# A change to a kernel

A Trainium2 kernel in Tile. Each change is traced through the code before it is run; then its result is given, and at the end why.

## The inputs

From the reference program:

~~~python
kernel_name = 'mk_adj_preln_d2_adj_512_f6270d'
def setup_inputs(seed: int = 0):
    np.random.seed(seed)
    _w = jnp.asarray
    def _rec_inputs():
        import jax
        import jax.numpy as jnp
        _gk = jax.random.key(seed)
        x = -0.0002928 + 1 * jax.random.normal(jax.random.fold_in(_gk, 1), (4096, 512), jnp.float32)
        _a = jax.random.bernoulli(jax.random.fold_in(_gk, 2), 0.00390625, (4096, 4096))
        _a = jnp.logical_or(_a, jnp.swapaxes(_a, -1, -2))
        _a = jnp.logical_or(_a, jnp.eye(4096, dtype=bool))
        _af = _a.astype(jnp.float32)
        _af = _af * jax.random.uniform(jax.random.fold_in(_gk, 3), (4096, 4096), jnp.float32, 0.05, 1)
        adj = _af
        return x, adj
    x, adj = _rec_inputs()
    def _L0_gnn_setup():
        import jax, jax.numpy as jnp
        import numpy as np
        N = 8192
        DIN = 512
        DOUT = 512
        key = jax.random.key(seed)
        k1, k2, k3 = jax.random.split(key, 3)
        x = jax.random.normal(k1, (N, DIN), dtype=jnp.float32)
        adj = jax.random.uniform(k2, (N, N), dtype=jnp.float32)
        W = jax.random.normal(k3, (DIN, DOUT), dtype=jnp.float32) * (1.0 / np.sqrt(DIN))
        b = jnp.zeros((DOUT,), dtype=jnp.float32)
        return {'x': x, 'adj': adj, 'W': W, 'b': b}
    _L0_gnn_all = _L0_gnn_setup()
    _L0_gnn_in = {k: v for k, v in _L0_gnn_all.items() if k in ('W', 'b', )}
    del _L0_gnn_all
    def _L1_gnn_setup():
        import jax, jax.numpy as jnp
        import numpy as np
        ALPHA = 0.2
        NEG_INF = -1000000000000.0
        key = jax.random.key(seed)
        k1, k2, k3, k4, k5 = jax.random.split(key, 5)
        N, F = (4096, 512)
        inp = jax.random.normal(k1, (N, F), dtype=jnp.float32)
        adj = jax.random.randint(k2, (N, N), 0, 2).astype(jnp.float32)
        W = jax.random.normal(k3, (F, F), dtype=jnp.float32) * (1.414 / np.sqrt(F))
        a = jax.random.normal(k4, (2 * F, 1), dtype=jnp.float32) * 0.05
        wtrans = jax.random.normal(k5, (2 * F, F), dtype=jnp.float32) * (1.414 / np.sqrt(1.5 * F))
        return {'inp': inp, 'adj': adj, 'W': W, 'a': a, 'wtrans': wtrans}
    _L1_gnn_all = _L1_gnn_setup()
    _L1_gnn_in = {k: v for k, v in _L1_gnn_all.items() if k in ('W', 'a', 'wtrans', )}
    del _L1_gnn_all
    return {
        "x": x,
        "adj": adj,
        "L0_gnn_W": _L0_gnn_in["W"],
        "L0_gnn_b": _L0_gnn_in["b"],
        "L1_gnn_W": _L1_gnn_in["W"],
        "L1_gnn_a": _L1_gnn_in["a"],
        "L1_gnn_wtrans": _L1_gnn_in["wtrans"],
    }
~~~

## The kernel

This version passes the check below. Parts that the changes do not touch are left out, as marked.

~~~python
from contextlib import ExitStack
from functools import partial
import concourse.bass as bass
import concourse.tile as tile
from concourse import bass_isa, mybir
from concourse._compat import with_exitstack
F32 = mybir.dt.float32
U8 = mybir.dt.uint8
U16 = mybir.dt.uint16
I32 = mybir.dt.int32
BF16 = mybir.dt.bfloat16
AF = mybir.ActivationFunctionType
ALU = mybir.AluOpType
AX = mybir.AxisListType
PSUM = bass.MemoryType.PSUM
DRAM = bass.MemoryType.DRAM
# ... lines 17 to 23 stand in the diff
EPS = 1e-5
ALPHA = 0.2
NEG = -1e12
RB = 64
SB = 32
NE = 8
CODES = (1, 3, 2, 16, 8, 12, 4)
CAPS = (88, 40, 88, 152, 88, 40, 88)
SHARES = (0.104, 0.0297, 0.104, 0.16, 0.104, 0.0297, 0.104)
NTAB = 8
CHUNKS = (8, 6, 8)
# ... lines 35 to 41 left out
ROW = 644
MAXS = 40.0
TINY = 2.0**-110
def dense_layer1(
    tc, adj_t, wtrans, out, x1_dram, table, s_all, t_all, ident, ones, load_adj_t, bank
):
    nc = tc.nc
    N, F = out.shape
    NJ, NB, NT, FC = N // P, N // IB, IB // P, F // P
    NP = NJ // 2
    QJ, QR = NJ // NE, N // NE + 1
    nm = {}
    run_max = {}
    with tc.tile_pool(name="inp", bufs=1) as inp_pool, tc.tile_pool(
        name="nm_even", bufs=1
    ) as nm_even, tc.tile_pool(name="nm_odd", bufs=1) as nm_odd, tc.tile_pool(
        name="ain1", bufs=2
    ) as ain, tc.tile_pool(name="mrow", bufs=1) as mrow, tc.tile_pool(
        name="q", bufs=2
    ) as qpool, tc.tile_pool(name="wt", bufs=1) as wt_pool, tc.tile_pool(
        name="rows", bufs=1
    ) as rows, tc.tile_pool(name="tmp", bufs=1) as tmp, tc.tile_pool(
        name="p", bufs=3
    ) as p_pool, tc.tile_pool(name="u", bufs=1) as u_pool, tc.tile_pool(
        name="work1", bufs=1
    ) as work, tc.tile_pool(name="small1", bufs=2) as small:
        nt_all = small.tile([P, NJ], F32, tag="nt_all", name="nt_all", bufs=1)
        nc.vector.tensor_scalar(nt_all, t_all, -1.0, None, ALU.mult)
        t02_all = small.tile([P, NJ], F32, tag="t02_all", name="t02_all", bufs=1)
        nc.vector.tensor_scalar(t02_all, t_all, ALPHA, None, ALU.mult)
        inp = []
        for j in range(NJ):
# ... lines 74 to 76 left out
            inp.append(h)
        def make_mask(pool, b, jp, at):
            m = pool.tile([P, 2, IB], U8, tag=f"nm{jp}", name=f"nm{b}_{jp}")
            nc.vector.tensor_scalar(m, at, 0.0, None, ALU.is_le)
            nm[b, jp] = m
        def fold_max(b, j):
            m = nm[b, j // 2][:, j % 2, :]
            if j == 0:
                run_max[b] = [
                    mrow.tile([P, IB], F32, tag=f"run{g}", name=f"run{g}_{b}") for g in range(2)
                ]
            for g, bias in enumerate((t_all, nt_all)):
                r = run_max[b][g]
                q = r if j == 0 else qpool.tile([P, IB], F32, tag="q", name=f"q{b}_{j}_{g}")
                nc.scalar.activation(q, m, AF.Identity, bias=bias[:, j : j + 1], scale=NEG)
# ... lines 92 to 96 left out
        def max_unit(b, jp):
            at = load_adj_t(ain, b, jp)
# ... lines 99 to 101 left out
        def make_rows(b):
            def tile_of(pool, tag):
                return pool.tile([P, IB], F32, tag=tag, name=f"{tag}_{b}")
            s_ps = bank(f"s_ps{b}")
# ... lines 106 to 194 left out
        for jp in range(NP):
# ... lines 196 to 248 left out
):
    nc = tc.nc
    N, F = x.shape
    NJ = N // P
    NP = NJ // 2
    FC = F // P
    RC = N // 4
    NR = N // RB
    NH = NR // 4
    EN = N // NE
    EJ = NJ // NE
# ... lines 260 to 266 left out
    TT = RPT * RB // P
# ... lines 268 to 271 left out
    sbuf = partial(tc.tile_pool, reuse_waits="tile")
    const = ctx.enter_context(sbuf(name="const", bufs=1))
    ps = ctx.enter_context(tc.tile_pool(name="ps", bufs=8, space=PSUM))
    dram = ctx.enter_context(tc.tile_pool(name="dram", bufs=1, space=DRAM))
    def bank(name):
        return ps.tile([P, 512], F32, tag="ps", name=name)
# ... lines 278 to 280 left out
    with sbuf(name="init", bufs=1) as init:
# ... lines 282 to 287 left out
        line = bank("line")
        nc.tensor.matmul(line[:, :P], column[0:1, :], ones[0:1, :], start=True, stop=True)
        nc.vector.tensor_tensor(ident, column, line[:, :P], ALU.is_equal)
    ident16 = const.tile([P, P], BF16, name="ident16")
# ... lines 292 to 307 left out
    off = [const.tile([NH, NE, NK], I32, name=f"off{g}") for g in range(2)]
    idx = [const.tile([P, NH, STR // P], I32, name=f"idx{g}") for g in range(2)]
    count = const.tile([P, 2, NK], F32, name="count")
    listed = const.tile([P, 2, NK], F32, name="listed")
    room = [const.tile([NH, 1], F32, name=f"room{g}") for g in range(2)]
    x1_dram = [dram.tile([P, F], F32, tag=f"x1d{j}", name=f"x1d{j}") for j in range(NJ)]
    table = [
        dram.tile([NE * ER, ROW], I32, tag=f"table{g}", name=f"table{g}") for g in range(NTAB)
# ... lines 316 to 318 left out
    lst_dram = [dram.tile([NH * STR, 1], F32, tag=f"ld{g}", name=f"ld{g}") for g in range(2)]
    def rows_of(g, e):
        return table[g][e * ER : e * ER + EN, :].rearrange("(k p) c -> p k c", p=P)
    def load_adj_t(pool, b, jp):
        at = pool.tile([P, 2, IB], F32, tag="ain", name=f"at{b}_{jp}")
# ... lines 324 to 331 left out
    def place(c, n, side):
        p = SHARES[c]
        return (n + side * 8 * (n * (1 - p)) ** 0.5) / p
    def window(n):
        c, r = steps[n]
        lo = max(8 * r, int(place(c, 8 * r, -1)) // 8 * 8) if r else 0
        return min(lo, EN - 64), min(EN, int(place(c, 8 * r + 8, 1)) // 8 * 8 + 8)
    def list_round(g, n):
        c, r = steps[n]
        if r == 0:
            keys[g] = make_pool.tile([P, EN], F32, tag="key", name=f"key{g}_{c}")
            lst[g] = make_pool.tile([P, max(CAPS)], F32, tag="lst", name=f"lst{g}_{c}")
            nc.vector.scalar_tensor_tensor(
                keys[g], codes[g], float(CODES[c]), rank, ALU.is_equal, ALU.mult
# ... lines 346 to 351 left out
    def count_listed(g, c, lst):
        one = make_pool.tile([P, EN], F32, tag="flag16", name=f"listed{g}_{c}")[:, : CAPS[c]]
        nc.vector.tensor_scalar(
            one, lst[:, : CAPS[c]], 0.0, None, ALU.is_gt
        )
        nc.vector.tensor_reduce(listed[:, g, c : c + 1], one, AX.X, ALU.add)
    def table_rows(g, c, lst):
        li = make_pool.tile([P, max(CAPS)], F32, tag="li", name=f"li{g}_{c}", bufs=2)
        li = li[:, : CAPS[c]]
        nc.vector.tensor_scalar(li, lst[:, : CAPS[c]], -1.0, base, ALU.mult, ALU.add)
        return li
    def join(g, li, n):
        c, e = n // NE, n % NE
        return nc.gpsimd.indirect_dma_start(
            out=lst_dram[g][:, :],
            out_offset=bass.IndirectOffsetOnAxis(ap=off[g][:, e, c : c + 1], axis=0),
            in_=li[e * NH : (e + 1) * NH, :],
            in_offset=None,
        )
    def deal(g):
        rows = make_pool.tile([P, EN], F32, tag="flag16", name=f"deal{g}")[:, : NH * STR // P]
# ... lines 373 to 376 left out
        turned = bank(f"deal_ps{g}")
        for c in range(NH * STR // P // P):
            part = slice(c * P, (c + 1) * P)
            nc.tensor.transpose(turned[:, part], rows[:, part], ident)
        nc.vector.tensor_copy(idx[g].rearrange("p b k -> p (b k)"), turned[:, : NH * STR // P])
        return i
    def mean_var(pool, xt, name, pin):
        st = pool.tile([P, 6], F32, tag="st", name=f"st{name}")
        i = nc.vector.bn_stats(st, xt)
        if pin:
            tc.keep_in_program_order(i)
        mv = pool.tile([P, 2], F32, tag="mv", name=f"mv{name}")
        nc.vector.bn_aggr(mv, st)
        return mv
    others = [g for g in range(NTAB) if g != tab0]
    def put_row(queue, g, j, h):
# ... lines 393 to 403 stand in the diff
                in_=table[2 * n // RPT],
                in_offset=bass.IndirectOffsetOnAxis(
# ... lines 406 to 412 stand in the diff
        return nc.vector.tensor_tensor(
            z, t.to_broadcast([P, n, RB]), s.unsqueeze(1).to_broadcast([P, n, RB]), ALU.add
        )
    def exps(z, p, bound=False, pin=False):
        nc.vector.scalar_tensor_tensor(z, z, ALPHA, z, ALU.mult, ALU.max)
# ... lines 418 to 420 left out
        for g in range(2):
            i = nc.scalar.activation(p[:, :, :, g], z, AF.Exp, scale=(1.0, -1.0)[g])
            if pin:
                tc.keep_in_program_order(i)
    def mask_out(r, p, mask):
        m = mask[:, :, r % RPT * RB : (r % RPT + 1) * RB]
        m = m.rearrange("p k (h i) -> p k h i", h=2)
        for g in range(2):
            e = p[:, :, :, g]
            nc.vector.scalar_tensor_tensor(e, m, 0.0, e, ALU.is_gt, ALU.mult)
    def half_products(r, u, p, row, chunks, end=True, pin=False):
        for ks in zip(*chunks):
            for h, k in enumerate(ks):
# ... lines 434 to 440 left out
                if pin:
                    tc.keep_in_program_order(i)
    def tree(pool, r, q, half, tag="tree", bufs=3):
        t = pool.tile([P, half, 2 * RB], F32, tag=tag, name=f"tree{r}", bufs=1)
        nc.vector.tensor_tensor(t, q[:, :half], q[:, half : 2 * half], ALU.add)
        while half > 2:
            n = half // 2
            nc.vector.tensor_tensor(t[:, :n], t[:, :n], t[:, half - n : half], ALU.add)
            half -= n
# ... lines 450 to 452 left out
    def inverse_sums(pool, r, total):
        cs = bank(f"cs{r}")
# ... lines 455 to 457 left out
        nc.vector.tensor_tensor(rl, rl, sign, ALU.mult)
        return rl
    def turn_u(r, u, ut):
        tp = ps.tile([P, FC, 2, 2, SB], F32, tag="ps", name=f"tp{r}")
        for c in range(FC):
            nc.tensor.transpose(
                tp[:, c].rearrange("p h g i -> p (h g i)"), u[:, c * P : (c + 1) * P], ident
            )
# ... lines 466 to 479 stand in the diff
                rank,
                [[-1, EN]],
                base=EN,
                channel_multiplier=0,
                allow_small_or_imprecise_dtypes=True,
            )
            before = pool.tile([P, NE + 1, NH], F32, name="before")
            nc.gpsimd.memset(before[:, 0, :], 0.0)
            for e in range(NE):
                nc.vector.tensor_tensor(
                    before[:, e + 1, :], before[:, e, :], ident[:, e * NH : (e + 1) * NH], ALU.add
                )
            start = pool.tile([NH, 1], F32, name="start")
            nc.gpsimd.iota(
                start,
                [[0, 1]],
                base=0,
                channel_multiplier=STR,
                allow_small_or_imprecise_dtypes=True,
            )
            return rank, before, start
        rank, before, start = list_tables(list_pool)
        codes, keys, lst = {}, {}, {}
        b_bc = wa_pool.tile([P, F], F32, name="b_bc")
        wa_bc = [wa_pool.tile([P, F], F32, tag=f"wa{g}", name=f"wa{g}") for g in range(2)]
        y_tiles = {}
# ... lines 506 to 529 stand in the diff
            op(both, code, keys[g], ALU.min)
            nc.vector.tensor_scalar(both, both, 0.0, 16.0, ALU.is_gt, ALU.mult)
            nc.vector.scalar_tensor_tensor(code, keys[g], 4.0, code, ALU.mult, ALU.add)
            op(code, code, both, ALU.max)
        def count_nodes(g, kinds):
            one = make_pool.tile([P, EN], F32, tag="flag16", name=f"one{g}_{kinds[0]}")
            for c in kinds:
                nc.vector.tensor_scalar(one, codes[g], float(CODES[c]), None, ALU.is_equal)
                nc.vector.tensor_reduce(count[:, g, c : c + 1], one, AX.X, ALU.add)
        def make_places(g):
            o_ps = ps.tile([NH, NE + 1, NK + 1], F32, tag="ps", name=f"o_ps{g}")
            for e in range(NE + 1):
                nc.tensor.matmul(
                    o_ps[:, e, 0:NK], before[:, e, :], count[:, g], start=True, stop=True
                )
            o = make_pool.tile([NH, NE, NK], F32, tag="o", name=f"o{g}")
            tot = make_pool.tile([NH, NK], F32, tag="tot", name=f"tot{g}")
            nc.vector.tensor_copy(tot, o_ps[:, NE, 0:NK])
            begin = make_pool.tile([NH, NK], F32, tag="begin", name=f"begin{g}")
            free = make_pool.tile([NH, 4], F32, tag="free", name=f"free{g}")
            op, one = nc.vector.tensor_tensor, nc.vector.tensor_scalar
# ... lines 551 to 553 left out
            one(at(begin, 1), at(tot, 0), float(INNER), None, ALU.max)
            op(at(begin, 2), at(begin, 1), at(tot, 1), ALU.add)
            op(at(begin, 3), at(begin, 2), at(tot, 2), ALU.add)
            one(at(begin, 3), at(begin, 3), float(FIRST), None, ALU.max)
            one(at(begin, 6), at(tot, 6), -1.0, float(LEN), ALU.mult, ALU.add)
            one(at(begin, 5), at(begin, 6), float(LEN - INNER), None, ALU.min)
            op(at(begin, 5), at(begin, 5), at(tot, 5), ALU.subtract)
            op(at(begin, 4), at(begin, 5), at(tot, 4), ALU.subtract)
            one(at(free, 0), at(begin, 2), -1.0, float(OUTER), ALU.mult, ALU.add)
            one(at(free, 1), at(begin, 5), float(OUTER - LEN), None, ALU.add)
            one(at(free, 2), at(begin, 4), float(MID), None, ALU.min)
            op(at(free, 2), at(free, 2), at(begin, 3), ALU.subtract)
            op(at(free, 2), at(free, 2), at(tot, 3), ALU.subtract)
            nc.vector.tensor_reduce(room[g], free[:, 0:3], AX.X, ALU.min)
            one(begin[:, 4:], begin[:, 4:], 0.0, None, ALU.max)
            for c in range(NK):
                one(o[:, :, c], o_ps[:, 0:NE, c], at(begin, c), float(LEN), ALU.add, ALU.min)
            one(off[g], o, start, None, ALU.add)
        def load_bias(ln_pool):
            b_row = ln_pool.tile([1, F], F32, tag="b_row", name="b_row", bufs=1)
            nc.scalar.dma_start(out=b_row, in_=b0)
            nc.gpsimd.partition_broadcast(b_bc, b_row)
        def load_weights(ln_pool):
            a_sb = small.tile([P, 2 * FC], F32, tag="a_sb", name="a_sb", bufs=1)
            tc.keep_in_program_order(nc.scalar.dma_start(out=a_sb, in_=a_cols))
            w1t = []
            for c in range(FC):
                w1t.append(ln_pool.tile([P, F], F32, tag="w1t", name=f"w1t{c}", bufs=FC))
                tc.keep_in_program_order(
# ... lines 583 to 585 left out
        def weight_rows(ln_pool, a_sb, w1t):
            wp = bank("wa_ps")
# ... lines 588 to 591 left out
            row = ln_pool.tile([2, F], F32, tag="wa_row", name="wa_row", bufs=1)
# ... lines 593 to 596 left out
        def normalize(out, xt, name, pin=False):
            mv = mean_var(small, xt, name, pin)
# ... lines 599 to 602 left out
            nc.vector.scalar_tensor_tensor(
                r[:, 1:2], mv[:, 0:1], -1.0, r[:, 0:1], ALU.mult, ALU.mult
            )
            return nc.scalar.activation(out, xt, AF.Relu, bias=r[:, 1:2], scale=r[:, 0:1])
        def load_x(x_pool, queue, j):
            xs[j] = x_pool.tile([P, F], F32, tag="xt", name=f"xt{j}")
            queue.dma_start(out=xs[j], in_=x[j * P : (j + 1) * P, :])
        def turn_x(ln_pool, j, pin=False):
            hx = ln_pool.tile([P, F], F32, tag="hx", name=f"hx{j}", bufs=2)
            normalize(hx, xs.pop(j), f"a{j}", pin)
            tp = bank(f"tx{j}")
            for c in range(FC):
# ... lines 615 to 617 left out
                if pin:
                    tc.keep_in_program_order(i)
            hx_t[j] = ln_pool.tile([P, F], F32, tag="hx_t", name=f"hx_t{j}", bufs=4)
            nc.vector.tensor_copy(hx_t[j], tp)
        def load_adj(ain, j):
            ars[j] = []
            for c in range(4):
                ar = ain.tile([P, RC], F32, tag="ain", name=f"ar{j}_{c}")
                nc.sync.dma_start(
                    out=ar, in_=adj[j * P : (j + 1) * P, c * RC : (c + 1) * RC]
                )
# ... lines 629 to 641 stand in the diff
                nc.tensor.matmul(
                    yp,
                    hx_t[j][:, c * P : (c + 1) * P],
# ... lines 645 to 649 left out
        def scale(yp, j):
            rs = small.tile([P, 2], F32, tag="rs", name=f"rs{j}")
            nc.vector.tensor_reduce(rs[:, 0:1], parts.pop(j), AX.X, ALU.add)
# ... lines 653 to 656 left out
            nc.vector.scalar_tensor_tensor(
                d, rs[:, 0:1], 0.0, rs[:, 1:2], ALU.is_gt, ALU.mult
# ... lines 659 to 663 left out
        def pack(pool, i0, j0, at, pin=False):
            nj, w = at.shape[1:]
            e, k = j0 // EJ, j0 % EJ
            late = late0 // EJ == e and i0 // TT == tab0
            if late:
                masks[i0] = late_m
            elif k == 0:
                masks[i0] = pool.tile([P, EJ, w], U8, tag="m", name=f"m{i0}_{j0}")
            m = masks[i0][:, k : k + nj]
            if pool is bits_pool:
                nc.scalar.activation(m, at, AF.Sign)
            else:
# ... lines 676 to 683 stand in the diff
                    c = late0 % EJ + n_late if late else 0
                    nc.gpsimd.dma_start(
                        out=rows_of(t, e)[
                            :, c:, ROW_W + (a - t * TT) * P // 4 : ROW_W + (b - t * TT) * P // 4
# ... lines 688 to 703 stand in the diff
        def affine(y, acc, j):
            nc.vector.scalar_tensor_tensor(y, acc, d_all[:, j : j + 1], b_bc, ALU.mult, ALU.add)
            return y
        def new_y(work, j):
            return work.tile([P, F], F32, tag="y", name=f"y{j}", bufs=4)
        def evict(i0, acc, work, _):
            return {
                i0 + k: affine(new_y(work, i0 + k), a, i0 + k) for k, a in enumerate(acc)
            }
        def join_blocks(i0, n, acc, work, new_w):
            ys = {}
            for x in range(n // 2):
                p16, p23, p45, p7 = acc[x]
                j0, j1 = i0 + x, i0 + n // 2 + x
# ... lines 718 to 741 left out
            if n > 2:
                for j, y in ys.items():
                    affine(y, y, j)
            return ys
        def finish0(work, j, y, h, prod):
            xt = xrs.pop(j)
# ... lines 748 to 751 left out
            if late0 <= j < late0 + n_late:
                tc.keep_in_program_order(i)
            def dot(g, vec):
                nc.vector.scalar_tensor_tensor(
                    prod(f"prod{j}_{g}"), h[:, :F], 1.0, wa_bc[g], ALU.mult, ALU.mult, accum_out=vec
# ... lines 757 to 764 left out
        def spread_s(i0, n):
            rows = bank(f"s_ps{i0}")
            nc.tensor.matmul(rows[:n, :P], s_all[:, i0 : i0 + n], ident, start=True, stop=True)
            row = small.tile([6, P], F32, tag="s_row", name=f"s_row{i0}", bufs=1)
            nc.scalar.copy(row[:n], rows[:n, :P])
            nc.scalar.dma_start(
                out=s_dram[i0 * P : (i0 + n) * P].rearrange("(k p) -> k p", p=P), in_=row[:n]
            )
        def load_at(pool, i0, n, j0, nj):
            at = pool.tile([P, nj, n * P], F32, tag="at", name=f"at{i0}_{j0}")
            nc.sync.dma_start(
                out=at,
                in_=adj_t[j0 * P : (j0 + nj) * P, i0 * P : (i0 + n) * P].rearrange(
                    "(c p) i -> p c i", p=P
                ),
            )
            return at
        def multiply(acc, j, at, between=None):
            for it, a in enumerate(acc):
                if between and it == len(acc) // 2:
                    between()
                nc.tensor.matmul(
                    a, at[:, 0, it * P : (it + 1) * P], y0[j], start=j == 0, stop=j == NJ - 1
                )
        H = F // 2
        ty = {}
        def sum_y(jp):
# ... lines 792 to 794 left out
            sub = partial(nc.vector.tensor_tensor, op=ALU.subtract)
# ... lines 796 to 811 left out
        def multiply_blocks(acc, n, jp, at, t):
            a, q = blocks_of(at, n), jp % (at.shape[1] // 2)
            ya, yb, s = y0[2 * jp], y0[2 * jp + 1], ty[jp]
            def product(x, out, left, right, first, final=False):
                i = nc.tensor.matmul(
                    out,
                    left[:, x * P : (x + 1) * P],
                    right,
# ... lines 820 to 822 left out
                if jp == 0:
                    tc.keep_in_program_order(i)
# ... lines 825 to 830 left out
            for x in range(n // 2):
                p16, p23, p45, _ = acc[x]
# ... lines 833 to 835 left out
                product(x, p45[:, H:], t[:, 0, q], ya[:, H:], False)
                product(x, p23[:, :H], a[:, q, 1, 0], yb[:, :H], True)
                product(x, p23[:, H:], t[:, 3, q], yb[:, H:], False)
# ... lines 839 to 845 stand in the diff
            for g in range(2):
                nc.gpsimd.dma_start(
                    out=lst_dram[g].rearrange("(p n) o -> p (n o)", p=P), in_=dummy
                )
            zero = ain.tile([P, RC], F32, tag="ain", name="zero")
            zero = zero[:, :ROW].bitcast(I32)
            nc.gpsimd.memset(zero, 0)
            for g in range(NTAB):
                nc.gpsimd.dma_start(
                    out=table[g].rearrange("(e r) c -> e r c", r=ER)[:, EN, :], in_=zero[:NE]
                )
            nc.gpsimd.dma_start(
# ... lines 858 to 863 stand in the diff
            load_x(x_pool, nc.scalar, 1)
            for c in range(FC):
                (nc.sync, nc.scalar)[c // 2].dma_start(out=w0_sb[:, c, :], in_=w0_src[:, c, :])
            for j in range(2, 4):
                load_x(x_pool, nc.scalar, j)
            warm = small.tile([P, 1], F32, tag="warm", name="warm0", bufs=1)
            tc.keep_in_program_order(
                nc.scalar.activation(warm, ones[:, 0:1], AF.Sqrt)
            )
            load_adj(ain, 0)
            ats = {0: load_at(at_pool, i0, n, 0, 1)}
            for j in range(2):
                turn_x(ln_pool, j)
            yps = {j: project(w0_sb, j) for j in range(2)}
            sum_adj(0, True)
            turn_x(ln_pool, 2, True)
# ... lines 880 to 885 stand in the diff
                    load_adj(ain, j + 1)
                    ats[j + 1] = load_at(at_pool, i0, n, j + 1, 1)
                    if j:
                        yps[j + 1] = project(w0_sb, j + 1)
                    sum_adj(j + 1, j < 3)
                if j == 3:
                    load_bias(ln_pool)
                if j == NJ - 8:
                    vectors = load_weights(ln_pool)
                if j == NJ - 2:
                    weight_rows(ln_pool, *vectors)
                turn = partial(turn_x, ln_pool, j + 3, j < 2) if j < NJ - 3 else None
                multiply(acc, j, ats[j], turn)
# ... lines 899 to 905 stand in the diff
        def make_lists(g):
            def rows_and_joins(c):
                count_listed(g, c, lst[g])
                li = table_rows(g, c, lst[g])
                joining.extend(partial(join, g, li, m) for m in range(c * NE, (c + 1) * NE))
                if c == NK - 1:
                    joining.append(partial(deal, g))
            listing.extend(partial(block_codes, g, b) for b in range(2))
            listing.append(partial(join_codes, g))
            listing.extend(partial(count_nodes, g, k) for k in ((0, 1), (2, 3), (4, 5), (6,)))
            listing.append(partial(make_places, g))
            for n, (c, r) in enumerate(steps):
                listing.append(partial(list_round, g, n))
                if r + 1 == CAPS[c] // 8:
                    listing.append(partial(rows_and_joins, c))
        def judge(small):
# ... lines 922 to 924 left out
            for g in range(2):
                nc.vector.tensor_reduce(ok[:, 4 + g : 5 + g], listed[:, g], AX.X, ALU.min)
            nc.vector.tensor_tensor(room[0], room[0], room[1], ALU.min)
            nc.vector.tensor_scalar(ok[:NH, 0:1], room[0], 0.0, None, ALU.is_ge)
            nc.vector.tensor_reduce(ok[:, 1:2], d_all, AX.X, ALU.min)
            nc.vector.tensor_scalar(ok[:, 1:2], ok[:, 1:2], 0.0, None, ALU.is_gt)
            for g, vec in enumerate((s_all, t_all)):
                sq = small.tile([P, NJ], F32, tag="sq", name=f"sq{g}", bufs=1)
                nc.vector.tensor_tensor(sq, vec, vec, ALU.mult)
                nc.vector.tensor_reduce(ok[:, 2 + g : 3 + g], sq, AX.X, ALU.max)
# ... lines 935 to 938 left out
            nc.vector.tensor_reduce(bad, ok[:, 0:7], AX.X, ALU.min)
            nc.vector.tensor_scalar(bad, bad, 0.0, None, ALU.is_equal)
            bad_ps = bank("bad_ps")
            nc.tensor.matmul(bad_ps[0:1, 0:1], bad, ones[:, 0:1], start=True, stop=True)
            verdict = const.tile([1, 1], I32, name="verdict")
            nc.vector.tensor_copy(verdict, bad_ps[0:1, 0:1])
            return verdict
        def group(b, work, at_pool, sum_pool, step, prod, n_h=2):
            nonlocal pending
            i0, n = GROUPS[b]
            nj = 8 // n
# ... lines 950 to 952 left out
            def prepare(jp):
                if 2 * jp % nj == 0:
                    ats[jp] = load_at(at_pool, i0, n, 2 * jp, nj)
                    sums[jp] = sum_at(sum_pool, ats[jp], n, f"sums{i0}_{jp}")
# ... lines 957 to 961 left out
            for j in order[:2]:
                if j not in xrs:
                    load_xr(j)
# ... lines 965 to 971 stand in the diff
                    acc = [
                        [*(bank(f"p{k}_{i0 + x}") for k in (16, 23, 45)), p7[:, x * H : (x + 1) * H]]
# ... lines 974 to 984 stand in the diff
                    finish0(work, j, ys.pop(j), h, prod)
                    if jp + 2 < pn:
                        load_xr(order[jp + 2])
                if jp == 8:
                    spread_s(p0, pn)
                if jp == NP - 4:
                    for k in (0, n // 2):
                        load_xr(i0 + k)
                step(jp)
            pending = (GROUPS[b], partial(join_blocks, i0, n, acc))
        t_pool = rest.enter_context(sbuf(name="t", bufs=1))
# ... lines 996 to 998 left out
        xin = rest.enter_context(sbuf(name="xin", bufs=2))
        make_pool = lists.enter_context(sbuf(name="make", bufs=1))
        with sbuf(name="work0", bufs=2) as work, sbuf(name="sums", bufs=3) as sum_pool, sbuf(name="at", bufs=6) as at_pool:
            def prod(name):
# ... lines 1003 to 1023 stand in the diff
        with sbuf(name="work2", bufs=2) as work, sbuf(name="sums2", bufs=2) as sum_pool, sbuf(name="at2", bufs=4) as at_pool, sbuf(name="scratch", bufs=1) as scratch, sbuf(name="pair", bufs=1) as pair:
            gts, ps0, totals, u0 = {}, {}, {}, {}
            blocks = (2 * PAIR0 + 1, 2 * PAIR0)
            n_block = CHUNKS[0] + CHUNKS[1]
            def row_tile(name):
                return bits_pool.tile([P, 4 * F], U8, tag="m", name=name).bitcast(F32)
            def gather0(a):
                if a < 2:
                    k = 1 - a
                    gt = y_pool.tile([P, Y_PARTS[k] * F], F32, tag=f"y{k}", name=f"g0_{a}")
                else:
                    gt = t_pool.tile([P, T_PARTS[0] * 3 * H], F32, tag="t0", name=f"g0_{a}")
                gt = gt[:, : CHUNKS[a] * ROW].bitcast(I32)
                gts[a] = gt.rearrange("p (k c) -> p k c", c=ROW)
                gather(gts[a], PAIR0, a)
# ... lines 1039 to 1043 left out
            def weights0(r):
# ... lines 1045 to 1047 left out
                if r == blocks[0]:
                    p = pair.tile([P, n, 2, 2, SB], F32, name=f"p{r}")
                else:
                    p = t_pool.tile([P, T_PARTS[1] * 3 * H], F32, tag="t1", name=f"p{r}")
                    p = p[:, : n * 2 * RB].rearrange("p (k h g i) -> p k h g i", h=2, g=2, i=SB)
                ps0[r] = p
                for gt, k, n in parts0(r):
                    scores(s_of0(r), z[:, k : k + n], gt[:, :, ROW_T : ROW_T + 1].bitcast(F32))
                exps(z, p[:, :nk], bound=True, pin=True)
                for gt, k, n in parts0(r):
                    mask_out(r, p[:, k : k + n], gt[:, :, ROW_W:].bitcast(U8))
                q = p[:, :nk].rearrange("p k h g i -> p k (h g i)")
                totals[r] = tree(scratch, r, q, nk // 2, "z", 2)
            def late_weights0(r):
                p, total = ps0[r][:, n_block : n_block + n_late], totals[r]
                z = row_tile(f"zl{r}")[:, : n_late * RB].rearrange("p (k c) -> p k c", c=RB)
                tc.keep_in_program_order(
# ... lines 1065 to 1067 left out
                k = late0 % EJ
# ... lines 1069 to 1072 left out
            def product0(r):
                u0[r] = bank(f"u{r}")
                def row(k):
                    gt, k0, n = parts0(r)[k >= parts0(r)[1][1]]
                    return gt[:, k - k0, :F].bitcast(F32)
                half_products(r, u0[r], ps0[r], row, HALVES[r % 2], False, r == blocks[0])
            def late_product0(r):
                def row(k):
                    return late_h[:, k - n_block, :F]
                late = range(n_block, n_block + n_late)
                half_products(r, u0[r], ps0[r], row, (late, late))
# ... lines 1084 to 1087 left out
            def step(jp):
# ... lines 1089 to 1100 left out
                if jp == NP - 1:
                    warm = small.tile([P, 1], F32, tag="warm", name="warm2", bufs=1)
                    tc.keep_in_program_order(
                        nc.scalar.activation(warm, ones[:, 0:1], AF.Sqrt)
                    )
            group(len(GROUPS) - 1, work, at_pool, sum_pool, step, row_tile, 3)
            k = late0 % EJ
            nc.gpsimd.dma_start(
                out=rows_of(tab0, late0 // EJ)[:, k : k + n_late, ROW_W:],
                in_=late_m[:, k : k + n_late].bitcast(I32),
            )
            product0(blocks[0])
            for j, y in pending[1](work, row_tile).items():
# ... lines 1114 to 1116 left out
            product0(blocks[1])
            for r in blocks:
                late_weights0(r)
# ... lines 1120 to 1126 stand in the diff
            slots = ((0, 0), (1, 0), (1, 2), (1, 1), (0, 1), (0, 2))
            g_pools = {s: pool("g%d%d" % s, 1) for s in slots}
            tmp, small, p_pool = pool("tmp", 1), pool("small1", 2), pool("p", 3)
# ... lines 1130 to 1133 left out
            gath, wgt, us, uts, srow = {}, {}, {}, {PAIR0: ut0}, {}
            def load_s(k):
                srow[k] = s_pool.tile([P, 4 * P], F32, tag="s", name=f"s{k}")
# ... lines 1137 to 1150 stand in the diff
                return (t[0], 0, t[0].shape[1]), (t[1], t[0].shape[1], t[1].shape[1])
            def weights(r):
                nk = sum(CHUNKS[r % 2 : r % 2 + 2])
                z = tmp.tile([P, nk, RB], F32, tag="z", name=f"z{r}", bufs=1)
                p = p_pool.tile([P, nk, 2, 2, SB], F32, tag="p", name=f"p{r}")
                s = srow[r // 8][:, r % 8 * RB : (r % 8 + 1) * RB]
                for gt, k, n in parts(r):
                    scores(s, z[:, k : k + n], gt[:, :, ROW_T : ROW_T + 1].bitcast(F32))
                    if r in first:
                        exps(z[:, k : k + n], p[:, k : k + n], pin=True)
                        mask_out(r, p[:, k : k + n], gt[:, :, ROW_W:].bitcast(U8))
                if r not in first:
                    exps(z, p)
                    for gt, k, n in parts(r):
                        mask_out(r, p[:, k : k + n], gt[:, :, ROW_W:].bitcast(U8))
                wgt[r] = (p, tree(small, r, p.rearrange("p k h g i -> p k (h g i)"), nk // 2))
            def product(r):
                p, total = wgt.pop(r)
                rl = None if r in first else inverse_sums(small, r, total)
                u = bank(f"u{r}")
                def row(k):
                    gt, k0, n = parts(r)[k >= parts(r)[1][1]]
                    return gt[:, k - k0, :F].bitcast(F32)
# ... lines 1174 to 1177 left out
            def turn(r):
                if r % 2 == 0:
                    uts[r // 2] = ut_pool.tile([P, 2, FC, P], F32, tag="ut", name=f"ut{r // 2}")
                turn_u(r, us.pop(r), uts[r // 2])
            def finish1(j):
                ut = uts.pop(j)
                x1 = work.tile([P, F], F32, tag="x1", name=f"x1_{j}")
                nc.sync.dma_start(out=x1, in_=x1_dram[j])
                po = bank(f"o1_{j}")
# ... lines 1187 to 1206 left out
            def copy_rows(queue, g, j, n):
                r = j // EJ * ER + j % EJ * P
# ... lines 1209 to 1212 left out
            for _ in range(2):
                tc.keep_in_program_order(load_s(wanted.pop(0)))
# ... lines 1215 to 1218 left out
            weights(order[0])
            weights(order[1])
            tc.keep_in_program_order(
# ... lines 1222 to 1228 stand in the diff
                        queue = nc.scalar if k == 1 else nc.sync
                        tc.keep_in_program_order(copy_rows(queue, later[k // 6], j, n))
                if k + 4 - k % 2 < len(order):
                    for a in ((0,), (1, 2))[k % 2]:
                        gather1(order[k + 4 - k % 2] // 2, a)
                if k + 2 < len(order):
                    weights(order[k + 2])
                    if wanted and order[k + 2] % 8 == 7:
                        load_s(wanted.pop(0))
                if k:
# ... lines 1239 to 1256 stand in the diff
                    finish1(order[k - 3] // 2)
            turn(order[-1])
            finish1(order[-1] // 2)
    sparse_layer1()
    bad = nc.values_load(
        verdict[0:1, 0:1],
# ... lines 1263 to 1266 left out
    with tc.If(bad > 0):
        dense_layer1(
            tc, adj_t, wtrans, out, x1_dram, table[tab0], s_all, t_all, ident, ones, load_adj_t, bank
        )
def kernel(x, adj, L0_gnn_W, L0_gnn_b, L1_gnn_W, L1_gnn_a, L1_gnn_wtrans):
# ... lines 1272 to 1285 left out
    arrays = {k: np.ascontiguousarray(v) for k, v in arrays.items()}
    nc = bacc.Bacc("TRN2", target_bir_lowering=False, num_devices=1)
    args = [
        nc.dram_tensor(k, v.shape, mybir.dt.from_np(v.dtype), kind="ExternalInput").ap()
        for k, v in arrays.items()
    ]
    args.append(nc.dram_tensor("out", (n, f), F32, kind="ExternalOutput").ap())
# ... lines 1293 to 1296 left out
~~~

## The check

Each version is built for the chip and then run in the instruction-level simulator with its race detector on. The run must end, and the outputs must be finite and agree with the reference within bounds. A version can fail by a data race, a semaphore race, a deadlock, NaN or inf, wrong values, a read of memory that it has not written, or a refusal by the build. The simulator fills memory that was never written with NaN and refuses most reads of bytes that still belong to an earlier tile. Tile gives a tile its slot at its first write; tiles of one tag take their slots in the order in which the code first writes them, while other ready work may be reordered; a deadlock over slots is found when the kernel is built.

## Change 1, to the kernel above

~~~diff
--- before.py
+++ after.py
@@ -17,7 +17,6 @@
 P = 128
 IB = 512
 GROUPS = ((28, 4), (16, 4), (26, 2), (20, 4), (0, 4), (4, 4), (8, 4), (12, 4), (24, 2))
-EARLY = {(24, 2): (3,)}
 PAIR0 = 16
 Y_PARTS = (8, 11, 13)
 T_PARTS = (7, 9)
@@ -393,11 +392,9 @@
         return queue.dma_start(
             out=rows_of(g, j // EJ)[:, j % EJ, :ROW_W], in_=h.bitcast(I32)
         )
-    def gather(gt, n, a, between=None):
+    def gather(gt, n, a, pin=False):
         c = sum(CHUNKS[:a])
         for k in range(CHUNKS[a]):
-            if between and k % 3 == 1:
-                between()
             i = nc.gpsimd.indirect_dma_start(
                 out=gt[:, k, :],
                 out_offset=None,
@@ -406,7 +403,7 @@
                     ap=idx[n // NH][:, n % NH, c + k : c + k + 1], axis=0
                 ),
             )
-            if between:
+            if pin:
                 tc.keep_in_program_order(i)
     def scores(s, z, t):
         n = z.shape[1]
@@ -466,14 +463,11 @@
         for g in range(2):
             half = ut[:, g, :, (r % 2) * RB : (r % 2 + 1) * RB]
             nc.scalar.copy(half.rearrange("p c (h i) -> p c h i", h=2), tp[:, :, :, g, :])
-    flag_pools, lates = (ctx.enter_context(ExitStack()) for _ in range(2))
-    flag_pool = flag_pools.enter_context(sbuf(name="flags", bufs=1, side="right"))
-    flags = [flag_pool.tile([P, EJ * NE, 4 * NH], BF16, name="flags0")]
-    late_mask = lates.enter_context(sbuf(name="late_mask", bufs=1, side="right"))
+    late_mask = ctx.enter_context(sbuf(name="late_mask", bufs=1, side="right"))
     late_m = late_mask.tile([P, EJ, TT * P], U8, name="late_m")
     with sbuf(name="y0", bufs=1) as y_pool, sbuf(name="wa", bufs=1) as wa_pool, sbuf(name="bits", bufs=4) as bits_pool, sbuf(name="small0", bufs=4) as small, ExitStack() as rest, ExitStack() as lists:
         list_pool = lists.enter_context(sbuf(name="list", bufs=1, side="right"))
-        flags.append(list_pool.tile([P, EJ * NE, 4 * NH], BF16, name="flags1"))
+        tally = [list_pool.tile([P, EN], I32, name=f"tally{g}") for g in range(2)]
         def list_tables(pool):
             rank = pool.tile([P, EN], F32, name="rank")
             nc.gpsimd.iota(
@@ -506,24 +500,19 @@
         for k in (2, 1, 0):
             y_tiles[k] = y_pool.tile([P, Y_PARTS[k] * F], F32, tag=f"y{k}", name=f"y{k}")
         xs, hx_t, ars, parts, y0, xrs = {}, {}, {}, {}, {}, {}
-        masks, marking = {}, []
+        masks, marks = {}, {}
         def block_codes(g, b):
-            bits = make_pool.tile([P, 2, EJ * NE, NH], BF16, tag="flag16", name=f"flag16_{g}_{b}")
-            kp = ps.tile([P, 2, EN], BF16, tag="ps", name=f"kp{g}_{b}")
-            for h in range(2):
-                nc.vector.tensor_scalar(bits[:, h], flags[g][:, :, 2 * b + h :: 4], 0.0, None, ALU.is_gt)
-                for k in range(EJ):
-                    nc.tensor.transpose(
-                        kp[:, h, k * P : (k + 1) * P],
-                        bits[:, h, k * NE : (k + 1) * NE].rearrange("p e b -> p (e b)"),
-                        ident16,
-                    )
             if b == 0:
                 codes[g] = code = make_pool.tile([P, EN], F32, tag="code", name=f"code{g}")
             else:
                 keys[g] = code = make_pool.tile([P, EN], F32, tag="key", name=f"code_b{g}")
-            nc.vector.tensor_copy(code, kp[:, 0])
-            nc.vector.scalar_tensor_tensor(code, kp[:, 1], 2.0, code, ALU.mult, ALU.add)
+            bits = make_pool.tile([P, EN], I32, tag="flag16", name=f"flag16_{g}_{b}")
+            one = nc.vector.tensor_scalar
+            one(bits, tally[g], 63 << 12 * b, None, ALU.bitwise_and)
+            one(code, bits, 0.0, None, ALU.is_gt)
+            one(bits, tally[g], 63 << 12 * b + 6, None, ALU.bitwise_and)
+            one(bits, bits, 0.0, 2.0, ALU.is_gt, ALU.mult)
+            nc.vector.tensor_tensor(code, code, bits, ALU.add)
         def join_codes(g):
             both = make_pool.tile([P, EN], F32, tag="flag16", name=f"both{g}")
             op, code = nc.vector.tensor_tensor, codes[g]
@@ -629,13 +618,33 @@
                 ars[j].append(ar)
         def sum_adj(j, pin):
             part = parts[j] = small.tile([P, 4], F32, tag="part", name=f"part{j}")
+            marks[j] = []
             for c, ar in enumerate(ars.pop(j)):
-                if c != 1:
-                    i = nc.scalar.activation(ar, ar, AF.Identity, accum_out=part[:, c : c + 1])
-                else:
-                    i = nc.vector.tensor_reduce(part[:, c : c + 1], ar, AX.X, ALU.add)
-                if pin:
-                    tc.keep_in_program_order(i)
+                m = mark_pool.tile([P, RC], BF16, tag="mark", name=f"mark{j}_{c}")
+                marks[j].append(m)
+                for i in (
+                    nc.scalar.activation(junk, ar, AF.Identity, accum_out=part[:, c : c + 1]),
+                    nc.vector.tensor_scalar(m, ar, 0.0, None, ALU.is_gt),
+                ):
+                    if pin:
+                        tc.keep_in_program_order(i)
+        def tally_up(j):
+            g, b = j // NH, j % NH
+            if b == 0:
+                counts[g] = bank(f"counts{g}")
+            for s in range(2):
+                for c, m in enumerate(marks[j]):
+                    x = s * NH + b
+                    nc.tensor.matmul(
+                        counts[g][c * 32 : (c + 1) * 32],
+                        weight[:, 31 - x : 63 - x],
+                        m[:, s * EN : (s + 1) * EN],
+                        start=b == 0 and s == 0,
+                        stop=b == NH - 1 and s == 1,
+                    )
+            del marks[j]
+            if b == NH - 1:
+                nc.vector.tensor_copy(tally[g], counts.pop(g))
         def project(w0_sb, j):
             yp = bank(f"yp{j}")
             for c in range(FC):
@@ -676,8 +685,6 @@
                 i = nc.vector.tensor_scalar(m, at, 0.0, None, ALU.is_gt)
                 if pin:
                     tc.keep_in_program_order(i)
-            m = masks[i0]
-            half, r = i0 // (NJ // 2), i0 % (NJ // 2) * 4
             if k + nj == EJ:
                 for t in range(i0 // TT, (i0 + w // P - 1) // TT + 1):
                     a, b = max(i0, t * TT), min(i0 + w // P, (t + 1) * TT)
@@ -688,16 +695,6 @@
                         ],
                         in_=masks[i0][:, c:, (a - i0) * P : (b - i0) * P].bitcast(I32),
                     )
-                marking.append(partial(
-                    nc.vector.tensor_reduce,
-                    flags[half].rearrange("p (k e) b -> p k e b", e=NE)[:, :, e, r : r + w // SB],
-                    m.bitcast(I32).rearrange("p c (b w) -> p c b w", w=SB // 4),
-                    AX.X,
-                    ALU.max,
-                ))
-        def mark():
-            while marking:
-                tc.keep_in_program_order(marking.pop(0)())
         def load_xr(j):
             xrs[j] = xin.tile([P, F], F32, tag="xr", name=f"xr{j}")
             nc.sync.dma_start(out=xrs[j], in_=x[j * P : (j + 1) * P, :])
@@ -839,7 +836,7 @@
                 if not last:
                     seventh(x)
         i0, n = GROUPS[0]
-        with sbuf(name="w0", bufs=1) as w0_pool, sbuf(name="ain", bufs=9) as ain, sbuf(name="xs", bufs=5) as x_pool, sbuf(name="at6", bufs=5) as at_pool, sbuf(name="bits6", bufs=3) as bits6, sbuf(name="ln", bufs=3) as ln_pool:
+        with sbuf(name="w0", bufs=1) as w0_pool, sbuf(name="ain", bufs=9) as ain, sbuf(name="xs", bufs=5) as x_pool, sbuf(name="at6", bufs=5) as at_pool, sbuf(name="bits6", bufs=3) as bits6, sbuf(name="ln", bufs=3) as ln_pool, sbuf(name="marks", bufs=6) as mark_pool:
             dummy = ain.tile([P, RC], F32, tag="ain", name="dummy")
             dummy = dummy[:, : NH * STR // P]
             nc.gpsimd.memset(dummy, float(EN))
@@ -858,6 +855,12 @@
                 out=rows_of(tab0, late0 // EJ)[:, late0 % EJ : late0 % EJ + n_late, :],
                 in_=zero.unsqueeze(1).to_broadcast([P, n_late, ROW]),
             )
+            junk = mark_pool.tile([P, RC], BF16, name="junk", bufs=1)
+            weight = mark_pool.tile([P, 63], BF16, name="weight", bufs=1)
+            nc.gpsimd.memset(weight, 0.0)
+            for k in range(P // SB):
+                nc.gpsimd.memset(weight[k * SB : (k + 1) * SB, 31:32], float(64**k))
+            counts = {}
             w0_sb = w0_pool.tile([P, FC, F], F32, name="w0_sb")
             w0_src = w0.rearrange("(c p) f -> p c f", p=P)
             load_x(x_pool, nc.sync, 0)
@@ -880,6 +883,7 @@
             scale(yps.pop(0), 0)
             acc = [bank(f"acc{i0 + k}") for k in range(n)]
             for j in range(NJ):
+                tally_up(j)
                 if j + 4 < NJ:
                     load_x(x_pool, nc.gpsimd, j + 4)
                 if j + 1 < NJ:
@@ -899,7 +903,6 @@
                 if j + 1 < NJ:
                     scale(yps.pop(j + 1), j + 1)
                 pack(bits6, i0, j, ats.pop(j), j < 2)
-                mark()
         pending = (GROUPS[0], partial(evict, i0, acc))
         listing, joining = [], []
         verdict = None
@@ -965,7 +968,6 @@
             for jp in range(NP):
                 if jp + 1 < NP:
                     prepare(jp + 1)
-                mark()
                 if jp == 0:
                     ys = take(work, prod)
                     p7 = bank(f"p7_{i0}")
@@ -974,11 +976,8 @@
                         for x in range(n // 2)
                     ]
                 multiply_blocks(acc, n, jp, ats[jp], sums[jp])
-                if (i0, n) not in EARLY and 2 * jp % nj == 0:
+                if 2 * jp % nj == 0:
                     pack(bits_pool, i0, 2 * jp, ats[jp])
-                for (e0, m), when in EARLY.items():
-                    if b in when:
-                        pack(bits_pool, e0, 2 * jp, load_at(at_pool, e0, m, 2 * jp, 2))
                 if jp < pn:
                     j = order[jp]
                     h = work.tile([P, ROW_W], F32, tag="h", name=f"h{j}", bufs=n_h)
@@ -1003,21 +1002,20 @@
                 return work.tile([P, F], F32, tag="q", name=name, bufs=1)
             for b in range(1, len(GROUPS) - 1):
                 def step(jp):
-                    if jp == 2 and b == 4:
+                    if jp == 4 and b == 1:
                         make_lists(1)
-                    for _ in range(2 if jp != 2 else 0):
-                        if listing:
-                            listing.pop(0)()
-                    for _ in range(1 + jp % 2):
-                        if joining:
-                            joining.pop(0)()
+                        make_lists(0)
+                    for todo, n in ((listing, 1 + (b > 2)), (joining, 1 + jp % 2)):
+                        for _ in range(n):
+                            if todo:
+                                todo.pop(0)()
                 group(b, work, at_pool, sum_pool, step, prod)
             while listing:
                 listing.pop(0)()
             while joining:
                 joining.pop(0)()
         lists.close()
-        late = lates.enter_context(sbuf(name="late", bufs=1, side="right"))
+        late = ctx.enter_context(sbuf(name="late", bufs=1, side="right"))
         late_h = late.tile([P, n_late, ROW_W], F32, name="late_h")
         ut0 = late.tile([P, 2, FC, P], F32, name="ut0")
         s_pair = late.tile([P, P], F32, name="s_pair")
@@ -1120,7 +1118,7 @@
             for r in blocks:
                 late_product0(r)
     def sparse_layer1():
-        nonlocal make_pool, rank, before, start, verdict
+        nonlocal verdict
         with ExitStack() as pools:
             def pool(name, bufs):
                 return pools.enter_context(sbuf(name=name, bufs=bufs))
@@ -1137,14 +1135,10 @@
                 return nc.sync.dma_start(
                     out=srow[k], in_=s_dram[4 * k * P : 4 * (k + 1) * P].partition_broadcast(P)
                 )
-            current = 0
-            def join_next():
-                if joining:
-                    tc.keep_in_program_order(joining.pop(0)())
             def gather1(n, a):
                 k = pairs.index(n)
                 gt = g_pools[k % 2, a].tile([P, CHUNKS[a], ROW], I32, tag="g", name=f"g{a}_{n}")
-                gather(gt, n, a, join_next if 3 < current < 30 else None)
+                gather(gt, n, a, True)
                 gath.setdefault(n, []).append(gt)
             def parts(r):
                 t = gath[r // 2][r % 2 : r % 2 + 2]
@@ -1222,7 +1216,6 @@
                 nc.scalar.dma_start(out=wt_sb, in_=wtrans.rearrange("(c p) f -> p c f", p=P))
             )
             for k, r in enumerate(order):
-                current = k
                 product(r)
                 if k % 6 == 1 and k // 6 < len(later):
                     for j, n in GROUPS[-2:]:
@@ -1239,18 +1232,6 @@
                     turn(order[k - 1])
                 if k == 2:
                     finish1(PAIR0)
-                if k == 3:
-                    lates.close()
-                    make_pool = pool("make1", 1)
-                    rank, before, start = list_tables(make_pool)
-                    make_lists(0)
-                if k > 3:
-                    for todo in listing[:5]:
-                        todo()
-                    del listing[:5]
-                if k == 23:
-                    while joining:
-                        joining.pop(0)()
                 if k == 40:
                     verdict = judge(small)
                 if k % 2 and k > 1:
~~~

### Trace

1. The hunks, in order.
 a. `EARLY` goes.
 b. `gather` loses `between` and gains `pin`.
 c. `flags0` goes; `late_mask` moves to `ctx`; `tally` (two [128, 512] I32) replaces `flags1` in `list_pool`.
 d. `block_codes` takes bit fields of `tally`, with no PSUM tile.
 e. `sum_adj` writes `junk` and marks; `tally_up` is new, with bank `counts{g}`.
 f. `pack` and `mark` lose the flag reduction.
 g. Pool `marks` opens (6 slots); `junk` and `weight` are set up; `tally_up(j)` starts each trip.
 h. Group (24, 2) packs in its own turn.
 i. Both lists are made in layer 0, from group 1.
 j. `late` moves to `ctx`; layer 1 loses `make1`, `join_next` and its draining.

2. Does the tally land where the flags did? N = 4096, NE = 8, EN = 512, RC = 1024, NH = 16. Column chunk c, half s covers sources of section e = 2c+s. `weight[:, 31 - x : 63 - x]` has 32 columns, and its nonzero one, index 31 of the tile, is local column x = 16s+b.
 So the output row is 32c+16s+b = 16e+b. j=0: g=0, b=0, rows 0 and 16 of each quadrant. j=15: b=15, rows 15 and 31. j=31: g=1, b=15. The slice runs 31:63 to 0:32, inside 63 columns.
 The old transpose put `(e b)` on partitions, and k*128+p on columns. The new column is the source within e, the same number. `adj[i, src]` equals `adj_t[src, i]`. The layout agrees.

3. Are the digits exact? Partitions 32k..32k+31 weigh 64^k: 1, 64, 4096, 262144, all exact in bf16. A digit is at most 32, under 64, so no carry. The largest sum is 32*266305 = 8521760, below 2^24; fp32 holds it and the I32 copy is exact.
 For b=0 the masks are 63 and 63<<6, for b=1 63<<12 and 63<<18 (the product and sum bind before the shift). Old sub-blocks were `2 * b + h`: the same. `code` becomes flag0 + 2*flag1, as before.

4. Are those operands legal? `bitwise_and` runs on I32 in SBUF with an integer immediate; the comparison with 0.0 is a separate instruction. Each masked value is below 2^24. The Trainium skill says the raw-bit mode takes an immediate as a raw 32-bit pattern, so an int is right provided the builder encodes it so; that encoding is not printed. `flag16` is still 2048 bytes. `tensor_tensor` mixes F32 and I32 inputs, converted on load.

5. Does accumulation survive two halves sharing rows? In quadrant c, b=0, s=0 has `start` and writes all 32 rows and 512 columns, with zeros outside row 0. s=1 has no start, finds the bits set and adds. Later trips add, through b=15. Quadrants 0..3 each get their own start in one bank; the Trainium skill's PSUM page states that the clear covers the bank times the written quadrants, so start on quadrant 1 leaves quadrant 0's bits.
 Output starts 0/32/64/96 with 32 columns are valid column tiles. K is 128 throughout, so there is one row tile. The result is read only after the last trip, by `tensor_copy(tally[g], counts.pop(g))`.

6. Can the eight PSUM slots run out? Long-lived in the first phase: four `acc` and one `counts`. Passing ones: a `yp` (scaled in the trip), a `tx`, and `wa_ps` at j=30: eight at most. `counts0` is copied at j=15 before `counts1` starts at j=16. Every releasing reader precedes, in the code, the writes that need its slot. Before the loop only `yp1` remains open, and `project` for j+1 begins at j=1.

7. Can the six mark slots lock? `sum_adj(0)` fills four. `tally_up(0)` reads all four before `sum_adj(1)` in the code. Marks 4 and 5 take the free slots, mark 6 takes mark 0's after its two matmuls. Pinned DVE waits then only look back. A middle trip, j=16, repeats this; j=31 adds none. `junk` is written only by ScalarE and read by nobody; `ar` is now read-only for ScalarE and VectorE, so neither disturbs the other. `part` stays F32.
 `weight` is fully zeroed before the four column writes, on quadrant starts.

8. Space in the first phase: marks 6*2048 + 2048 + 128 = 14464 bytes; the flags return 8192 and tally takes 4096: a net growth near 10 KiB. Printed tiles: y0 65536, wa 6144, bits 8192, late_m 2048, list about 6900, w0 8192, ain 36864, xs 10240, at6 10240, bits6 6144, ln about 24576, marks 14464, constants and small about 6500. That is near 206000 of about 212,800. The fit is likely, but const and ln have unprinted lines.

9. Do the lists finish, and can `li` lock? Per g: 8 items, 73 rounds (11+5+11+19+11+5+11) and 7 joins of rows, so 88; 176 in all. Trips: group 1 from jp=4 gives 12, group 2 gives 16, groups 3 to 7 give 160: 188. Any rest is drained before `lists.close()`.
 `li` has 2 slots, so it is enough that list c's eight joins are coded before list c+2 is written. At two items per trip, c=0 to c=2 is 18 items, 9 trips, about 13 joins against 8. c=3 to c=5 is also 9 trips, c=4 to c=6 likewise. The row orders of `steps` are in unprinted lines; this takes them in ascending c. `code`, `key` and `lst` pass from g=1 to g=0 after the last reading of g=1.
 `deal(1)` precedes `gather0`, and `idx[0]` is now complete before layer 1. `o_ps` and `deal_ps` use one bank beside the seven of a four-wide group.

10. What of removed early packing? Group 8 now packs (24, 2): nj = 4, so each `at` opens a [128, 4, 256] mask, and sends it to table 24//4 = 6. `gather0` reads table 32//8 = 4. Layer 1's reads of table 6 follow in code. The `m` slots are shared with `row_tile`, whose printed uses are short; some uses of z are not printed. Nothing of `mark`, `marking` or `EARLY` remains in printed lines.

11. Layer 1: pinned gathers follow program order; each one coded in the loop needs a slot that `product(r)` earlier in the loop frees. No printed name is left undefined. `judge` at k=40 reads `room` and `listed`, both filled.
 `late_mask` and `late` now stay open to the end, also over `dense_layer1`, which formerly began after `lates.close()`. This adds late_m 2048, ut0 4096, s_pair 512 and late_h, less the 4096 of flags0. The dense total cannot be formed, as its body is unprinted. The right-side order, late_mask, list, list closed, late, stays nested.

12. Weighing: no printed line leads to a fault. The riskiest new access is the four-quadrant accumulation into `counts`, closed by `start=b == 0 and s == 0` with full 32-row writes. Remaining doubts are space in the first phase and under the dense branch, and builder rules on the bitwise immediate. The forecast is that the version passes; a refusal over space would be the next likeliest.

Verdict before the run: it passes the check (chance of passing: 79 in 100).

### Result

The version passed the check. It also gave the right result on a Trainium2 chip.

## Why change 1 passed

A near version deadlocked:

~~~text
DeadlockException: Deadlock detected!
Tile at28_5_650 (needed by I-651, InstDMACopy from kernel.py::772) is waiting for a slot of tag 'at' of pool 'at6' (bufs=5); all of that tag's slots are held by at28_0_277, at28_1_377, at28_2_442, at28_3_510, at28_4_578.
Tile mark1_2_386 (needed by I-388, InstTensorScalarPtr from kernel.py::627) is waiting for a slot of tag 'mark' of pool 'marks' (bufs=6); all of that tag's slots are held by mark0_0_326, mark0_1_329, mark0_2_332, mark0_3_335, mark1_0_380, mark1_1_383.
[cut]
~~~

From that version to this one:

~~~diff
--- before.py
+++ after.py
@@ -884,4 +884,5 @@
             acc = [bank(f"acc{i0 + k}") for k in range(n)]
             for j in range(NJ):
+                tally_up(j)
                 if j + 4 < NJ:
                     load_x(x_pool, nc.gpsimd, j + 4)
@@ -903,5 +904,4 @@
                     scale(yps.pop(j + 1), j + 1)
                 pack(bits6, i0, j, ats.pop(j), j < 2)
-                tally_up(j)
         pending = (GROUPS[0], partial(evict, i0, acc))
         listing, joining = [], []
~~~

The easiest place to break was the ring of six `mark` slots. Each `sum_adj` writes four marks, and only the matmuls of `tally_up` release them. With `tally_up(j)` first in the trip, the four marks of j are read before `sum_adj(j + 1)`, in the code's order, needs slots: marks 4 and 5 take the free ones, and the later two follow matmuls that look only backwards.

The near version called `tally_up(j)` last. In trip 0 the four marks of `sum_adj(1)` then came on top of the four unread ones of `sum_adj(0)`, eight for six slots; the message shows `mark1_2_386` waiting on all six, mark0_0 to mark1_1. That write is pinned on VectorE (`j < 3`). Likely closing of the cycle: the `counts0` bank now comes after the bank of `turn_x` for tile 3 in tag `ps`, whose pinned transposes need a pinned `bn_stats` behind the blocked mark. The matmuls of trip 0 into `acc[2]` and `acc[3]`, whose banks are first written after that of tile 3, stand behind it too, which fits `at28_5_650` waiting while at28_0 is held.

The rule comes from the check's text (first writes of a tag in code order, deadlock found at build) and the message. The tally itself holds: the largest sum, 8521760, is below 2^24, and the PSUM page limits each start to its own quadrants.

The trace in hindsight. Step 7 decided it: "`tally_up(0)` reads all four before `sum_adj(1)` in the code" is exactly the order that the near version reversed. Recounted: 14464 bytes for the marks pool, 176 list items against 188 turns, 18 items from c=0 to c=2. Step 6's eight banks is an upper bound; at j=30 `turn` is None, so seven are open. Steps 4, 8, 9, 10 and 11 rested partly on left-out lines: the immediate's encoding, const and ln sizes, the order of `steps`, other uses of z, the dense body. The result settles both space doubts as far as the build goes, and the chip also gave the right result. It agrees with the encoding but does not prove it alone, since `with tc.If(bad > 0):` can send a run whose lists fail `judge` to the dense branch.

To carry over. When a change adds a ring of tiles filled by pinned instructions and emptied by another engine, count first writes against slots in code order, and check that the releasing readers stand before the first write that exceeds the ring.
